# A change to a kernel

A Trainium2 kernel in raw Bass. Each change is traced through the code before it is run; then its result is given, and at the end why.

## The inputs

From the reference program:

~~~python
kernel_name = 'mk_decoder_postln_d1_seqx_r4_299f48'
~~~

The reference program's inputs, by name, type and shape:

~~~text
x: float32 [8, 512, 256]
ctx_1024: float32 [8, 64, 256]
L0_attn_ln_g: float32 [256]
L0_attn_ln_b: float32 [256]
L0_attn_W_in: float32 [1024, 256]
L0_attn_conv_w: float32 [512, 4]
L0_attn_conv_b: float32 [512]
L0_attn_W_x: float32 [48, 512]
L0_attn_W_dt: float32 [512, 16]
L0_attn_dt_bias: float32 [512]
L0_attn_A_log: float32 [512, 16]
L0_attn_D: float32 [512]
L0_attn_W_out: float32 [256, 512]
L0_xattn_Wq: float32 [256, 256]
L0_xattn_Wk: float32 [256, 256]
L0_xattn_Wv: float32 [256, 256]
L0_xattn_gru_wih: float32 [768, 256]
L0_xattn_gru_whh: float32 [768, 256]
L0_xattn_gru_bih: float32 [768]
L0_xattn_gru_bhh: float32 [768]
L0_xattn_slot_norm_w: float32 [256]
L0_xattn_input_norm_w: float32 [256]
L0_ffn_W_fc: float32 [1024, 256]
L0_ffn_W_proj: float32 [256, 1024]
~~~

## The kernel

This version passes the check below. Parts that the changes do not touch are left out, as marked.

~~~python
from contextlib import ExitStack
import numpy as np
import concourse.bass as bass
from concourse import mybir
F32 = mybir.dt.float32
BF16 = mybir.dt.bfloat16
ALU = mybir.AluOpType
ACT = mybir.ActivationFunctionType
AX = mybir.AxisListType
P = 128
BATCH, L, E = 8, 512, 256
DIN, NS, DTR, KC = 512, 16, 16, 4
M = 64
F = 4 * E
NI = 3
ET, DT, FT, TT = E // P, DIN // P, F // P, L // P
BC = 2 * NS
PAIRS = NS // 2
GROUPS = DT * PAIRS
LAG = 2
SCALE = float(E) ** -0.5
LN_EPS, RMS_EPS = 1e-5, 1e-6
BETA, THRESHOLD, STEPS = 0.9, 1.0, 5
HR = 4
DR = 3
HB = 3
Q = 32
def spike_points():
    one, beta = np.float32(THRESHOLD), np.float32(BETA)
    def spikes(y):
        mem, n = np.float32(0.0), 0
        for _ in range(STEPS):
            mem = beta * mem + y - one * np.float32(mem > one)
            n += int(mem > one)
        return n
# ... lines 36 to 43 left out
LN_EXP = "natural_log_exp_and_others"
COLS = {}
# ... lines 46 to 50 left out
NCOLS = _at
COUNTS = """
# ... lines 53 to 55 left out
op_full res_done post_stat post_aggr post_ve post_rs post_norm post_full hT_loaded
c_sq c_ve c_rs c_norm x_full pnT_ready g_ready vw_ready sq_ready lnss_done rsb_done mx_done sc_done ex_done
rz_done cs_eps rc_done an_done trz_ready r_ready z_ready zh_done v1_done n_ready nz_done h_done
xs_done x2_stat x2_aggr x2_ve x2_rs x2_norm x2T_ready
f_full unit_read f_sq fd_full spike x2_kept out_res out_stat out_aggr out_ve out_rs out_shift out_norm
xin_load xres_load ctx_load out_store
""".split()
def decoder_layer(nc, bc_dram, x, ctx_in, cols_d, w_inT, w_xT, w_dtT, w_outT, wq_d, wk_d, wv_d, wihT, whhT, w_fcT, w_prT, out):
    with ExitStack() as ctx:
        def sb(name, shape, dt=F32):
            return ctx.enter_context(nc.sbuf_tensor(name, shape, dt))
        def ps(name, shape):
            return ctx.enter_context(nc.psum_tensor(name, shape, F32))
# ... lines 69 to 72 left out
        whh = sb("whh", [P, ET, 3 * E])
        wvih = sb("wvih", [P, ET, 3 * E])
        mqk = sb("mqk", [P, ET, E])
        w_fc = sb("w_fc", [P, ET, F])
        w_pr = sb("w_pr", [P, FT, E])
        cols = sb("cols", [P, NCOLS])
        neg_a = sb("neg_a", [P, DT * NS])
        half_b = sb("half_b", [P, 6])
        half_d = sb("half_d", [P, DT])
        g_scale = sb("g_scale", [P, ET])
        ident = sb("ident", [P, P])
        ones = sb("ones", [P, M])
        mhalf = sb("mhalf", [P, TT])
        rms_eps = sb("rms_eps", [P, 1])
# ... lines 87 to 96 left out
        xin = sb("xin", [P, TT, E])
# ... lines 98 to 101 left out
        cb = sb("cb", [P, NS, L])
        bb = sb("bb", [P, HB, 2, L])
        x1 = sb("x1", [P, TT, E])
        hT = sb("hT", [P, ET, L])
        x2 = sb("x2", [P, TT, E])
        x2_old = sb("x2_old", [P, TT, E])
        x2T = sb("x2T", [P, ET, L])
        xs = sb("xs", [P, 4, 2 * L])
        tr, tz, zh, nn = (xs[:, j, :] for j in range(4))
        one_z = uth[:].rearrange("p c t -> p (c t)")
        y_sb = sb("y_sb", [P, 2 * L])[:]
        reg_m = sb("reg_m", [P, 4 * L])
# ... lines 114 to 116 left out
        cnt = sb("cnt", [P, 2 * L], BF16)[:]
        st = sb("st", [P, 2 * L])
        sc, rt = st[0:M, 0:L], st[0:M, L:2 * L]
        xn = st[:].rearrange("p (i e) -> p i e", e=E)
        ex = sb("ex", [2 * M, L])
        sums = sb("sums", [2 * M, 2])
        rc = sb("rc", [P, TT])
        gT = sb("gT", [P, ET, M])
        pnT = sb("pnT", [P, ET, M])
        vw = sb("vw", [2 * M, 3 * P])
        ctxt = sb("ctxt", [M, E])
        small = sb("small", [M, 8])
        stats = {n: (sb(f"{n}_st", [P, TT, 6]), sb(f"{n}_mv", [P, TT, 2]), sb(f"{n}_var", [P, TT]),
                     sb(f"{n}_rstd", [P, TT])) for n in ("next", "post", "x2", "out")}
        shift = {n: sb(f"{n}_sh", [P, TT]) for n in ("next", "out")}
        pb = ps("pb", [P, 4, L])
        py = ps("py", [P, L])
        pc = ps("pc", [P, L])
        px = ps("px", [P, 2, L])
        g_banks = (px[:, 0, :], px[:, 1, :], pb[:, 3, :])
        gate_bank = (g_banks[1], g_banks[2], g_banks[0], g_banks[1])
        cand_bank = (g_banks[2], g_banks[0])
        XR = 11
        dt_banks = (pb[:, 0, :], pc[:], py[:], pb[:, 3, :])
        u_banks = (px[:, 0, :], px[:, 1, :], pb[:, 3, :], px[:, 0, :])
        def x2T_bank(e, mamba):
            return (pb[:, 0, :], py[:])[e] if mamba else px[:, e, :]
        def op_bank(i2):
            return pb[:, 1 + i2 // 2, (i2 % 2) * E:(i2 % 2 + 1) * E]
        s = {n: ctx.enter_context(nc.semaphore(n)) for n in COUNTS}
        first_x_in = ctx.enter_context(nc.semaphore("first_x_in"))
        late_weights_in = ctx.enter_context(nc.semaphore("late_weights_in"))
        weights_in = ctx.enter_context(nc.semaphore("weights_in"))
        consts_done = ctx.enter_context(nc.semaphore("consts_done"))
        params_done = ctx.enter_context(nc.semaphore("params_done"))
        setup_full = ctx.enter_context(nc.semaphore("setup_full"))
        setup_copied = ctx.enter_context(nc.semaphore("setup_copied"))
        a_done = ctx.enter_context(nc.semaphore("a_done"))
        arrived = ctx.enter_context(nc.semaphore("arrived"))
        resumed = ctx.enter_context(nc.semaphore("resumed"))
        go = ctx.enter_context(nc.semaphore("go"))
        def col(name, j):
            return cols[:, COLS[name].start + j:COLS[name].start + j + 1]
        def tokens(dram, b):
            return dram[bass.ds(b, 1)].rearrange("a (i p) e -> (a p) i e", p=P)
        wq, wk, wv = (xs[:, 0:2, :].rearrange("p a (b t) -> p (a b) t", b=2)[:, j, :].rearrange("p (k n) -> p k n", k=ET) for j in range(3))
        wih = xs[:, 2:4, :].rearrange("p a t -> p (a t)")[:, 0:ET * 3 * E].rearrange("p (k n) -> p k n", k=ET)
        def pair(half, q):
            return bc_dram[half, 2 * q:2 * q + 2, :].rearrange("n t -> (n t)").partition_broadcast(P)
        def k_rows(w):
            return w.rearrange("(k p) n -> p k n", p=P)
# ... lines 168 to 170 left out
        MERGE_SLOT = 10
        CTX_AT = 4
        ROUNDS_AT = (0, 10, 20)
        GATES_AT = (3, 4, 7, 8)
        UNITS_AT = (9, 11, 12, 13, 14, 15, 16, 17, 19, 20, 22, 23, 24, 25, 27, 28)
        STORE_AT = 11
        block = ctx.enter_context(nc.Block())
        def meet(eng, nxt):
            eng.drain().then_inc(arrived, 1)
            eng.wait_ge(go, nxt)
            eng.sem_inc(resumed, 1)
        def iterations(eng, body):
            for i in range(3):
                body(i, True, i >= 1, i >= 2, False)
            with eng.Fori(3, BATCH) as i:
                body(i, True, True, True, True)
            for i in range(BATCH, BATCH + 3):
                body(i, False, i == BATCH, i <= BATCH + 1, True)
        SLOTS = GROUPS + LAG + 1
        SPIKE_AT = spike_points()
        SPIKE_OPS = STEPS + 1
        UPS = FT // 2
        def chunk_end(g):
            c, r = divmod(g - LAG, PAIRS)
            return c - 1 if 1 <= c <= DT and r == 0 else None
        plan = {}
        ENGINES = ("pe", "act", "dve", "pool")
        def place(position, *steps, on=ENGINES):
            for engine in on:
                plan.setdefault((engine, position), []).extend(steps)
# ... lines 201 to 209 left out
            for position, step in ((("mid", b + 2), ("score", k)), (("mid", b + 3), ("soft", k)), (b + 3, ("recol", k)), (("mid", b + 4), ("renorm", k)),
                                   (("mid", b + 7), ("hold", k))):
                place(position, step, on=("dve",))
            for position, step in ((b + 6, ("keep", k)), (b + 7, ("cand", k))):
                place(position, step, on=("pool",))
        place("start", ("ctx", 0), ("spike", 0), ("ctx_norm",))
        place("head", ("ctx", 1), ("ctx", 2), ("ctx", 3), on=("pe",))
        place("head", ("ctx", 1), on=("act",))
        for n in range(1, SPIKE_OPS):
            place("head", ("spike", n), on=("dve",))
        place(0, ("ctx", 2), ("ctx", 3), ("rest",), on=("act",))
        place(1, ("sp_exp",), on=("act",))
        place(2, ("sp_ln",), on=("act",))
        place(4, ("out_stats",))
# ... lines 224 to 227 left out
        for position, (half, name, j) in zip(UNITS_AT, units):
# ... lines 229 to 249 left out
        SPIKE_STEPS = ("spike", "out_stats", "out_shift", "out_norm")
        FFN_STEPS = ("up", "down", "keep_x2")
        MAMBA_STEPS = ("next_stats", "next_shift", "next_norm", "turn", "u", "conv", "uth", "ugate", "sp_exp", "sp_ln", "dt", "rest", "zed")
# ... lines 253 to 270 left out
        def _(sp_):
# ... lines 272 to 291 left out
            def body(i, mamba, slots, ffn, spikes):
                waits = []
                if mamba:
                    sp_.dma_start(xin[:], tokens(x, (i + 1) % BATCH)).then_inc(s["xin_load"], 16)
                    waits += ["xin_load", "ctx_load"]
                    for g in range(GROUPS):
                        q = g % PAIRS
                        if g >= HB:
                            sp_.wait_ge(s["mul_done"], g - HB + 1)
                        sp_.dma_start(bb[:, g % HB].rearrange("p n t -> p (n t)"), pair(0, q)).then_inc(s[f"b_in{g % HB}"], 16)
                        if g == CTX_AT:
                            if slots:
                                sp_.wait_ge(s["pnT_ready"], 2)
                            sp_.dma_start(ctxt[:], ctx_in[bass.ds(i, 1)].rearrange("a m e -> (a m) e")).then_inc(s["ctx_load"], 16)
                        if g == STORE_AT and spikes:
                            store_out(i)
                        if g < PAIRS:
                            sp_.dma_start(cb[:, 2 * q:2 * q + 2, :].rearrange("p n t -> p (n t)"), pair(1, q)).then_inc(s[f"cb_in{q}"], 16)
                if spikes:
                    if not mamba:
                        store_out(i)
                    waits += ["out_store"]
                if mamba:
                    if slots:
                        sp_.wait_ge(s["h_done"], NI)
                    else:
                        sp_.wait_ge(s["scan_done"], GROUPS)
                    sp_.dma_start(xres, tokens(x, i)).then_inc(s["xres_load"], 16)
                    waits += ["xres_load"]
                    keep_rows()
                for w in waits:
                    sp_.wait_ge(s[w], 16)
                sp_.wait_ge(arrived, 4)
                sp_.sem_clear(range(s[COUNTS[0]].num, s[COUNTS[-1]].num + 1))
                sp_.sem_clear(arrived)
                sp_.sem_inc(go, 1)
            iterations(sp_, body)
        @block.gpsimd
        def _(pool):
            pool.memset(ones[:], 1.0).then_inc(consts_done, 1)
            pool.memset(mhalf[:], -0.5).then_inc(consts_done, 1)
            pool.memset(rms_eps[:], RMS_EPS).then_inc(consts_done, 1)
            pool.memset(ident[:], 0.0).then_inc(consts_done, 1)
            pool.memset(d_a[:, :, :, 0:1], 0.0).then_inc(consts_done, 1)
            pool.wait_ge(consts_done, 5)
            pool.affine_select(out=ident[:], in_=ident[:], compare_op=ALU.not_equal, fill=1.0, base=0,
                               pattern=[[-1, P]], channel_multiplier=1).then_inc(consts_done, 1)
            def rstd(name):
                pool.wait_ge(s[f"{name}_ve"], 1)
                pool.tensor_tensor(stats[name][3][:], stats[name][2][:], mhalf[:], ALU.pow).then_inc(s[f"{name}_rs"], 1)
            rstd("next")
            meet(pool, 1)
            def slot_step(step, k=0, j=0, back=0, ffn=False, spikes=False, mamba=False, slots=False):
                if (step, k) == ("ctx", 0):
                    pool.wait_ge(s["c_ve"], 1)
                    pool.tensor_tensor(small[:, 2:3], small[:, 1:2], mhalf[0:M, 0:1], ALU.pow).then_inc(s["c_rs"], 1)
                elif step == "keep":
                    pool.wait_ge(s["z_ready"], 2 * k + 1)
                    pool.tensor_tensor(zh, tz, hT[:].rearrange("p a t -> p (a t)"), ALU.mult).then_inc(s["zh_done"], 1)
                elif step == "cand":
                    pool.wait_ge(s["n_ready"], ET * (k + 1))
                    pool.wait_ge(s["z_ready"], 2 * k + 2)
                    pool.tensor_tensor(nn, nn, one_z, ALU.mult).then_inc(s["nz_done"], 1)
                    pool.wait_ge(s["nz_done"], k + 1)
                    pool.wait_ge(s["zh_done"], k + 1)
                    pool.tensor_tensor(hT[:].rearrange("p a t -> p (a t)"), nn, zh, ALU.add).then_inc(s["h_done"], 1)
                elif (step, k) == ("final", 1):
                    rstd("x2")
                elif step == "out_stats":
                    rstd("out")
                elif step == "next_stats":
                    rstd("next")
                elif step == "dt":
                    step_size(k)
            def step_size(c):
                pool.wait_ge(s["sp_ln"], c + 1)
                pool.tensor_tensor(dt[:, c], dt[:, c], sp[:, c], ALU.add).then_inc(s["dt_ready"], 1)
            def body(i, mamba, slots, ffn, spikes):
                def filler(position):
                    take("pool", position, slot_step, mamba, slots, ffn, spikes)
                filler("start")
                if mamba:
                    step_size(0)
                for g in range(SLOTS):
                    if mamba and g < GROUPS:
                        q = g % PAIRS
                        pool.wait_ge(s["scan_done"], g + 1)
                        pool.wait_ge(s[f"cb_in{q}"], 16)
                        pool.tensor_tensor(h[:, g % HR], h[:, g % HR], cb[:, 2 * q:2 * q + 2], ALU.mult).then_inc(s["hc_done"], 1)
                    if mamba and chunk_end(g) is not None:
                        c = chunk_end(g)
                        pool.wait_ge(s["ypost_done"], c + 1)
                        pool.tensor_tensor(yv[:, c], yv[:, c], sz[:, c], ALU.mult).then_inc(s["yz_done"], 1)
                    filler(g)
                if mamba:
                    rstd("post")
                meet(pool, i + 2)
            iterations(pool, body)
        @block.tensor
        def _(pe):
            def merge_weights():
                pe.wait_ge(late_weights_in, 16 * len(late_loads))
                for e1 in range(ET):
                    for d in range(ET):
                        mm = pe.matmul(px[:, e1, 0:E], wk[:, d, e1 * P:(e1 + 1) * P], wq[:, d, :], start=(d == 0), stop=(d == ET - 1))
                mm.then_inc(setup_full, 1)
                for e1 in range(ET):
                    pe.wait_ge(setup_copied, e1 + 1)
                    for j in range(2):
                        for d in range(ET):
                            mm = pe.matmul(px[:, j, 0:384], wv[:, d, e1 * P:(e1 + 1) * P], wih[:, d, j * 384:(j + 1) * 384],
                                           start=(d == 0), stop=(d == ET - 1))
                    mm.then_inc(setup_full, 1)
# ... lines 405 to 418 left out
            def x_proj():
                pe.wait_ge(s["u_ready"], DT)
                for c in range(DT):
                    mm = pe.matmul(px[:, 1, :], w_x[:, c], u2[:, c], start=(c == 0), stop=(c == DT - 1))
                mm.then_inc(s["xproj_full"], 1)
# ... lines 424 to 426 left out
            for c in range(DT):
                u_proj(c)
            pe.wait_ge(params_done, 3)
            x_proj()
            meet(pe, 1)
            def slot_step(step, k=0, j=0, back=0, ffn=False, spikes=False, mamba=False, slots=False):
                if step == "ctx":
                    if k == 1:
                        pe.wait_ge(s["c_norm"], 1)
                        for e in range(ET):
                            mm = pe.transpose(px[:, 0, e * M:(e + 1) * M], ctxt[:, e * P:(e + 1) * P], ident[0:M, 0:M])
                        mm.then_inc(s["x_full"], 1)
                    if k == 2:
                        pe.wait_ge(s["pnT_ready"], 2)
                        for e in range(ET):
                            for d in range(ET):
# ... lines 443 to 545 left out
            def out_proj(c):
                for i2 in range(TT):
                    mm = pe.matmul(op_bank(i2), yv[:, c, i2 * P:(i2 + 1) * P], w_out[:, c], start=(c == 0 and i2 % 2 == 0), stop=(c == DT - 1),
                                   skip_group_check=True)
                    if c == DT - 1:
                        mm.then_inc(s["op_full"], 1)
# ... lines 552 to 596 left out
            def body(i, mamba, slots, ffn, spikes):
                def filler(position):
                    take("pe", position, slot_step, mamba, slots, ffn, spikes)
                if mamba:
                    dt_proj()
                filler("start")
                filler("head")
                for g in range(SLOTS):
                    if mamba:
                        if chunk_end(g) is not None:
                            y_back(chunk_end(g), reads_before_slot(g) if ffn else 0)
                        if LAG <= g < GROUPS + LAG:
                            hsum(g - LAG)
                        if g == MERGE_SLOT and not slots:
                            merge_weights()
                    filler(g)
                filler("end")
                if mamba:
                    pe.wait_ge(s["scan_done"], GROUPS)
                    pe.wait_ge(s["yz_done"], DT - 1)
                    for c in range(DT - 1):
                        out_proj(c)
                filler("late")
                if mamba:
                    pe.wait_ge(s["yz_done"], DT)
                    out_proj(DT - 1)
                    x_proj()
                    pe.wait_ge(s["post_norm"], TT)
                    if slots:
                        pe.wait_ge(s["x2T_ready"], ET)
                    for e in range(ET):
                        for i2 in range(TT):
                            mm = pe.transpose((pc, py)[e][:, i2 * P:(i2 + 1) * P], x1[:, i2, e * P:(e + 1) * P], ident[:])
                        mm.then_inc(s["post_full"], 1)
                meet(pe, i + 2)
            iterations(pe, body)
        @block.scalar
        def _(act):
            def merge_weights():
                act.wait_ge(setup_full, 1)
                act.activation(mqk[:], px[:, :, 0:E], ACT.Copy).then_inc(setup_copied, 1)
                for e1 in range(ET):
                    act.wait_ge(setup_full, 2 + e1)
                    act.activation(wvih[:, e1, :].rearrange("p (j n) -> p j n", n=384), px[:, :, 0:384], ACT.Copy).then_inc(setup_copied, 1)
            act.wait_ge(weights_in, 16 * len(loads))
            act.activation(neg_a[:], cols[:, COLS["A_log"]], ACT.Exp).then_inc(a_done, 1)
            def shifted(name, src, dst):
                act.wait_ge(s[f"{name}_shift"], 1)
                for i2 in range(TT):
                    act.activation(dst[:, i2], src[:, i2], ACT.Identity, scale=stats[name][3][:, i2:i2 + 1],
                                   bias=shift[name][:, i2:i2 + 1]).then_inc(s[f"{name}_norm"], 1)
            def next_copies():
                for e in range(ET):
# ... lines 650 to 660 left out
            def keep_bc():
                act.wait_ge(s["xproj_full"], 1)
                act.activation(xp, px[:, 1, :], ACT.Copy).then_inc(s["bc_kept"], 1)
# ... lines 664 to 674 left out
            meet(act, 1)
            def softplus_parts(c):
                act.wait_ge(s["pre_full"], 1 + c)
                act.activation(dt[:, c], dt_banks[c], ACT.Relu, bias=col("dt_bias", c))
                act.activation(sp[:, c], dt_banks[c], ACT.Abs, bias=col("dt_bias", c)).then_inc(s["sp_abs"], 1)
            def slot_step(step, k=0, j=0, back=0, ffn=False, spikes=False, mamba=False, slots=False):
                if step == "rest":
                    softplus_parts(2)
                    softplus_parts(3)
                    return
                if step == "ctx":
                    if k == 0:
                        act.activation(sc[:, 0:E], ctxt[:], ACT.Square, accum_out=small[:, 0:1]).then_inc(s["c_sq"], 1)
                    if k == 1:
                        act.wait_ge(s["x_full"], 1)
                        for e in range(ET):
                            act.activation(pnT[:, e], px[:, 0, e * M:(e + 1) * M], ACT.Copy, scale=col("input_w", e)).then_inc(s["pnT_ready"], 1)
                    if k == 2:
                        act.wait_ge(s["x_full"], 2)
                        for e in range(ET):
                            act.activation(gT[:, e], px[:, 1, e * M:(e + 1) * M], ACT.Copy, scale=g_scale[:, e:e + 1]).then_inc(s["g_ready"], 1)
                    if k == 3:
                        for j in range(2):
# ... lines 698 to 775 left out
            def body(i, mamba, slots, ffn, spikes):
                def filler(position):
                    take("act", position, slot_step, mamba, slots, ffn, spikes)
                filler("start")
                if mamba or slots:
                    act.preload_act_table_set(LN_EXP)
                if mamba:
                    softplus_parts(0)
                    act.wait_ge(s["sp_abs"], 1)
                    act.activation(sp[:, 0], sp[:, 0], ACT.Exp, scale=-1.0).then_inc(s["sp_exp"], 1)
                    act.wait_ge(s["sp_exp"], 1)
                    act.activation(sp[:, 0], sp[:, 0], ACT.Ln, bias=1.0).then_inc(s["sp_ln"], 1)
                    softplus_parts(1)
                filler("head")
                def decay(g):
                    c, n = g // PAIRS, 2 * (g % PAIRS)
                    if g % PAIRS == 0:
                        act.wait_ge(s["dt_ready"], c + 1)
                    if g >= DR:
                        act.wait_ge(s["scan_done"], g - DR + 1)
                    for j in range(2):
                        ins = act.activation(d_a[:, g % DR, j, 1:], dt[:, c, 1:], ACT.Exp, scale=neg_a[:, c * NS + n + j:c * NS + n + j + 1])
                    ins.then_inc(s["da_ready"], 1)
                for g in range(SLOTS):
                    if mamba:
                        if g == 0:
                            decay(0)
                            decay(1)
                        if g + 2 < GROUPS:
                            decay(g + 2)
                        if g > LAG and (g - LAG) % PAIRS == PAIRS - 1:
                            c = (g - LAG) // PAIRS
                            act.wait_ge(s["hsum_done"], PAIRS * (c + 1))
                            act.wait_ge(s["dt_ready"], DT)
                            act.activation(yv[:, c], py[:], ACT.Copy).then_inc(s["yt_ready"], 1)
                        if g == MERGE_SLOT and not slots:
                            merge_weights()
                    filler(g)
                filler("end")
                if mamba:
                    keep_bc()
                    for e in range(ET):
                        act.wait_ge(s["post_full"], e + 1)
                        act.activation(hT[:, e], (pc, py)[e][:], ACT.Copy).then_inc(s["hT_loaded"], 1)
                meet(act, i + 2)
            iterations(act, body)
        @block.vector
        def _(dve):
            def norm_stats(name, src):
                st, mv, var, _ = stats[name]
                for i2 in range(TT):
                    dve.bn_stats(st[:, i2], src[:, i2]).then_inc(s[f"{name}_stat"], 1)
                dve.wait_ge(s[f"{name}_stat"], TT)
                for i2 in range(TT):
                    dve.bn_aggr(mv[:, i2], st[:, i2]).then_inc(s[f"{name}_aggr"], 1)
                dve.wait_ge(s[f"{name}_aggr"], TT)
                dve.tensor_scalar(var[:], mv[:, :, 1], LN_EPS, None, ALU.add).then_inc(s[f"{name}_ve"], 1)
            def norm_apply(name, src, dst):
                _, mv, _, rstd = stats[name]
                dve.wait_ge(s[f"{name}_rs"], 1)
                for i2 in range(TT):
                    dve.tensor_scalar(dst[:, i2], src[:, i2], mv[:, i2, 0:1], rstd[:, i2:i2 + 1], ALU.subtract,
                                      ALU.mult).then_inc(s[f"{name}_norm"], 1)
            def norm_shift(name):
                dve.wait_ge(s[f"{name}_rs"], 1)
# ... lines 841 to 861 left out
            dve.tensor_tensor(half_b[:], cols[:, COLS["bih"]], cols[:, COLS["bhh"]], ALU.add).then_inc(params_done, 1)
# ... lines 863 to 921 left out
                    dve.tensor_scalar(rc[:], px[:, 0, 0:TT], RMS_EPS, None, ALU.add).then_inc(s["cs_eps"], 1)
# ... lines 923 to 926 left out
                    dve.scalar_tensor_tensor(ex[:], ex[:], sums[:, 1:2], px[:, 0, :], ALU.mult, ALU.mult).then_inc(s["an_done"], 1)
# ... lines 928 to 931 left out
                        dve.scalar_tensor_tensor(cand_bank[j2], cand_bank[j2], col("bhh", 4 + j2), tr[:, j2 * L:(j2 + 1) * L], ALU.add,
                                                 ALU.mult).then_inc(s["v1_done"], 1)
# ... lines 934 to 958 left out
            def body(i, mamba, slots, ffn, spikes):
                def filler(position):
                    take("dve", position, slot_step, mamba, slots, ffn, spikes)
                filler("start")
                filler("head")
                def step_input(c):
                    dve.wait_ge(s["dt_ready"], c + 1)
                    dve.tensor_tensor(pb[:, 0, :], dt[:, c], u2[:, c], ALU.mult).then_inc(s["dtu_ready"], 1)
                def mul(g):
                    c = g // PAIRS
                    dve.wait_ge(s[f"b_in{g % HB}"], 16 * (g // HB + 1))
                    if g % PAIRS == 0:
                        dve.wait_ge(s["dtu_ready"], c + 1)
                    if g:
                        dve.wait_ge(s["scan_done"], g)
                    dve.tensor_tensor(pb[:, 1:3, :], bb[:, g % HB], pb[:, 0:1, :].to_broadcast([P, 2, L]),
                                      ALU.mult).then_inc(s["mul_done"], 1)
                def scan(g):
                    dve.wait_ge(s["da_ready"], g + 1)
                    dve.wait_ge(s["mul_done"], g + 1)
                    if g >= HR:
                        dve.wait_ge(s["hsum_done"], g - HR + 1)
                    dve.tensor_tensor_scan(h2[:, g % HR], d_a2[:, g % DR], pb[:, 1:3, :].rearrange("p a t -> p (a t)"), 0.0,
                                           ALU.mult, ALU.add).then_inc(s["scan_done"], 1)
                for g in range(SLOTS):
                    if mamba:
                        if g == 0:
                            step_input(0)
                            mul(0)
                        if g < GROUPS:
                            scan(g)
                    filler(("mid", g))
                    if mamba:
                        if g < GROUPS - PAIRS and g % PAIRS == PAIRS - 1:
                            step_input(g // PAIRS + 1)
                        if g + 1 < GROUPS:
                            mul(g + 1)
                        if chunk_end(g) is not None:
                            c = chunk_end(g)
                            dve.wait_ge(s["yback_full"], c + 1)
                            dve.scalar_tensor_tensor(yv[:, c], u2[:, c], half_d[:, c:c + 1], pc[:], ALU.mult, ALU.add).then_inc(s["ypost_done"], 1)
                        if g == MERGE_SLOT and not slots:
                            dve.wait_ge(late_weights_in, 16 * len(late_loads))
                            dve.tensor_scalar(w_out[:], w_out[:], 0.5, None, ALU.mult)
                    filler(g)
                filler("end")
                if mamba:
                    dve.wait_ge(s["xres_load"], 16)
                    for i2 in range(TT):
                        dve.wait_ge(s["op_full"], 2 * (i2 // 2) + 2)
                        dve.scalar_tensor_tensor(xres[:, i2], xres[:, i2], 2.0, op_bank(i2), ALU.mult, ALU.add).then_inc(s["res_done"], 1)
                    dve.wait_ge(s["res_done"], TT)
                    norm_stats("post", xres)
                filler("post")
                if mamba:
                    norm_apply("post", xres, x1)
                meet(dve, i + 2)
            iterations(dve, body)
def kernel(**inputs):
    import numpy as np
    import concourse.bacc as bacc
    from concourse.bass_utils import run_bass_kernel_spmd
    def rows(a, n):
        a = np.asarray(a).reshape(n, P, -1)
        return a.transpose(1, 0, 2).reshape(P, -1)
# ... lines 1024 to 1042 left out
    args = [nc.dram_tensor(k, a.shape, F32, kind="ExternalInput").ap() for k, a in arrays.items()]
    out = nc.dram_tensor("x_out", (BATCH, L, E), F32, kind="ExternalOutput").ap()
    bc_dram = nc.dram_tensor("bc_rows", (2, NS, L), F32, kind="Internal").ap()
# ... lines 1046 to 1049 left out
~~~

## The check

Each version is built for the chip and then run in the instruction-level simulator with its race detector on. The run must end, and the outputs must be finite and agree with the reference within bounds. A version can fail by a data race, a semaphore race, a deadlock, NaN or inf, wrong values, a read of memory that it has not written, or a refusal by the build. The simulator fills memory that was never written with NaN and refuses most reads of bytes that still belong to an earlier tile.

## Change 1, to the kernel above

~~~diff
--- before.py
+++ after.py
@@ -59,6 +59,10 @@
 xs_done x2_stat x2_aggr x2_ve x2_rs x2_norm x2T_ready
 f_full unit_read f_sq fd_full spike x2_kept out_res out_stat out_aggr out_ve out_rs out_shift out_norm
 xin_load xres_load ctx_load out_store
+""".split()
+LAST = """
+e_up e_relu e_hid e_y e_spike e_res e_stat e_aggr e_var e_rstd e_shift e_norm e_store
+q_hT q_norm q_col q_spread q_gate q_cand_h q_cand_x q_sq q_h q_x2 q_x2T q_copied
 """.split()
 def decoder_layer(nc, bc_dram, x, ctx_in, cols_d, w_inT, w_xT, w_dtT, w_outT, wq_d, wk_d, wv_d, wihT, whhT, w_fcT, w_prT, out):
     with ExitStack() as ctx:
@@ -128,7 +132,7 @@
         small = sb("small", [M, 8])
         stats = {n: (sb(f"{n}_st", [P, TT, 6]), sb(f"{n}_mv", [P, TT, 2]), sb(f"{n}_var", [P, TT]),
                      sb(f"{n}_rstd", [P, TT])) for n in ("next", "post", "x2", "out")}
-        shift = {n: sb(f"{n}_sh", [P, TT]) for n in ("next", "out")}
+        shift = {n: sb(f"{n}_sh", [P, TT]) for n in ("next", "post", "out")}
         pb = ps("pb", [P, 4, L])
         py = ps("py", [P, L])
         pc = ps("pc", [P, L])
@@ -144,6 +148,7 @@
         def op_bank(i2):
             return pb[:, 1 + i2 // 2, (i2 % 2) * E:(i2 % 2 + 1) * E]
         s = {n: ctx.enter_context(nc.semaphore(n)) for n in COUNTS}
+        s.update({n: ctx.enter_context(nc.semaphore(n)) for n in LAST})
         first_x_in = ctx.enter_context(nc.semaphore("first_x_in"))
         late_weights_in = ctx.enter_context(nc.semaphore("late_weights_in"))
         weights_in = ctx.enter_context(nc.semaphore("weights_in"))
@@ -174,18 +179,28 @@
         GATES_AT = (3, 4, 7, 8)
         UNITS_AT = (9, 11, 12, 13, 14, 15, 16, 17, 19, 20, 22, 23, 24, 25, 27, 28)
         STORE_AT = 11
+        hid_last = cb[:, 0:FT, :]
+        y_last = (y_sb, pb[:, 0:2, :].rearrange("p a t -> p (a t)"), pb[:, 2:4, :].rearrange("p a t -> p (a t)"))
+        x2_last = (x2_old, x2, xin)
+        sum_last = (reg_m[:, 0:2 * L], bb[:, 0].rearrange("p n t -> p (n t)"), bb[:, 1].rearrange("p n t -> p (n t)"))
+        out_last = (reg_m[:, 2 * L:4 * L], bb[:, 2].rearrange("p n t -> p (n t)"), dt[:, 0:2, :].rearrange("p c t -> p (c t)"))
+        norm_last = ("out", "next", "post")
+        up_last = (pc, py)
+        cand_last = (pb[:, 2, :], g_banks[2])
+        HALF = TT // 2
+        def blocks(tile, i2):
+            return tile[:, i2 * E:(i2 + 1) * E]
         block = ctx.enter_context(nc.Block())
         def meet(eng, nxt):
             eng.drain().then_inc(arrived, 1)
             eng.wait_ge(go, nxt)
             eng.sem_inc(resumed, 1)
-        def iterations(eng, body):
+        def iterations(eng, body, drain):
             for i in range(3):
                 body(i, True, i >= 1, i >= 2, False)
             with eng.Fori(3, BATCH) as i:
                 body(i, True, True, True, True)
-            for i in range(BATCH, BATCH + 3):
-                body(i, False, i == BATCH, i <= BATCH + 1, True)
+            drain()
         SLOTS = GROUPS + LAG + 1
         SPIKE_AT = spike_points()
         SPIKE_OPS = STEPS + 1
@@ -213,8 +228,8 @@
             for position, step in ((b + 6, ("keep", k)), (b + 7, ("cand", k))):
                 place(position, step, on=("pool",))
         place("start", ("ctx", 0), ("spike", 0), ("ctx_norm",))
-        place("head", ("ctx", 1), ("ctx", 2), ("ctx", 3), on=("pe",))
-        place("head", ("ctx", 1), on=("act",))
+        place("head", ("load",), ("ctx", 1), ("ctx", 2), ("ctx", 3), on=("pe",))
+        place("head", ("load",), ("ctx", 1), on=("act",))
         for n in range(1, SPIKE_OPS):
             place("head", ("spike", n), on=("dve",))
         place(0, ("ctx", 2), ("ctx", 3), ("rest",), on=("act",))
@@ -325,7 +340,14 @@
                 sp_.sem_clear(range(s[COUNTS[0]].num, s[COUNTS[-1]].num + 1))
                 sp_.sem_clear(arrived)
                 sp_.sem_inc(go, 1)
-            iterations(sp_, body)
+            def drain():
+                for r, b in enumerate(range(BATCH - 3, BATCH)):
+                    for half in range(2):
+                        sp_.wait_ge(s["e_norm"], TT * r + HALF * (half + 1))
+                        sp_.dma_start(out[b].rearrange("(i p) e -> p i e", p=P)[:, half * HALF:(half + 1) * HALF],
+                                      out_last[r][:, half * L:(half + 1) * L].rearrange("p (i e) -> p i e", e=E)).then_inc(s["e_store"], 16)
+                sp_.wait_ge(s["e_store"], 16 * 6)
+            iterations(sp_, body, drain)
         @block.gpsimd
         def _(pool):
             pool.memset(ones[:], 1.0).then_inc(consts_done, 1)
@@ -386,7 +408,22 @@
                 if mamba:
                     rstd("post")
                 meet(pool, i + 2)
-            iterations(pool, body)
+            def drain():
+                def rstd_last(r, half):
+                    at = slice(half * HALF, (half + 1) * HALF)
+                    pool.wait_ge(s["e_var"], 2 * r + half + 1)
+                    pool.tensor_tensor(stats[norm_last[r]][3][:, at], stats[norm_last[r]][2][:, at], mhalf[:, at], ALU.pow).then_inc(s["e_rstd"], 1)
+                slot_step("ctx", 0)
+                rstd_last(0, 0)
+                slot_step("keep", 0)
+                rstd_last(0, 1)
+                slot_step("keep", 1)
+                slot_step("keep", 2)
+                rstd("x2")
+                for r in (1, 2):
+                    for half in range(2):
+                        rstd_last(r, half)
+            iterations(pool, body, drain)
         @block.tensor
         def _(pe):
             def merge_weights():
@@ -430,9 +467,16 @@
             x_proj()
             meet(pe, 1)
             def slot_step(step, k=0, j=0, back=0, ffn=False, spikes=False, mamba=False, slots=False):
+                if step == "load":
+                    for e in range(ET):
+                        for i2 in range(TT):
+                            mm = pe.transpose(px[:, e, i2 * P:(i2 + 1) * P], x1[:, i2, e * P:(e + 1) * P], ident[:])
+                        mm.then_inc(s["post_full"], 1)
+                    return
                 if step == "ctx":
                     if k == 1:
                         pe.wait_ge(s["c_norm"], 1)
+                        pe.wait_ge(s["hT_loaded"], ET)
                         for e in range(ET):
                             mm = pe.transpose(px[:, 0, e * M:(e + 1) * M], ctxt[:, e * P:(e + 1) * P], ident[0:M, 0:M])
                         mm.then_inc(s["x_full"], 1)
@@ -621,15 +665,110 @@
                     pe.wait_ge(s["yz_done"], DT)
                     out_proj(DT - 1)
                     x_proj()
-                    pe.wait_ge(s["post_norm"], TT)
-                    if slots:
-                        pe.wait_ge(s["x2T_ready"], ET)
+                meet(pe, i + 2)
+            def drain():
+                def up(r, f):
+                    if f >= 2 or r:
+                        pe.wait_ge(s["e_relu"], FT * r + f - 1)
+                    if r and f == 0:
+                        pe.wait_ge(s["q_copied"], ET)
                     for e in range(ET):
-                        for i2 in range(TT):
-                            mm = pe.transpose((pc, py)[e][:, i2 * P:(i2 + 1) * P], x1[:, i2, e * P:(e + 1) * P], ident[:])
-                        mm.then_inc(s["post_full"], 1)
-                meet(pe, i + 2)
-            iterations(pe, body)
+                        mm = pe.matmul(up_last[f % 2][:], w_fc[:, e, f * P:(f + 1) * P], x2T[:, e], start=(e == 0), stop=(e == ET - 1))
+                    mm.then_inc(s["e_up"], 1)
+                def down(r, i2):
+                    if i2 == 0:
+                        pe.wait_ge(s["e_hid"], FT * (r + 1))
+                    for f in range(FT):
+                        mm = pe.matmul(blocks(y_last[r + 1], i2), hid_last[:, f, i2 * P:(i2 + 1) * P], w_pr[:, f],
+                                       start=(f == 0), stop=(f == FT - 1))
+                    mm.then_inc(s["e_y"], 1)
+                def norms(k):
+                    if k == 0:
+                        pe.wait_ge(s["vw_ready"], 2)
+                    for e in range(ET):
+                        pe.wait_ge(s["q_sq"], ET * k + e + 1)
+                        pe.matmul(px[0:M, 0, :], gT[:, e], hT[:, e], start=(e == 0), stop=(e == ET - 1))
+                        mm = pe.matmul(px[M:2 * M, 0, :], ones[:, 0:M], nn[:, e * L:(e + 1) * L], start=(e == 0), stop=(e == ET - 1))
+                    mm.then_inc(s["q_norm"], 1)
+                def gate_h(k, j):
+                    if j == 0 and k:
+                        pe.wait_ge(s["trz_ready"], 4 * k)
+                    if j == 1 and k:
+                        pe.wait_ge(s["n_ready"], ET * k)
+                    if j >= 2:
+                        pe.wait_ge(s["trz_ready"], 4 * k + j - 1)
+                    for e in range(ET):
+                        pe.matmul(gate_bank[j], whh[:, e, j * P:(j + 1) * P], hT[:, e], start=(e == 0), stop=False)
+                def gate_x(k, j):
+                    rows = slice((j % 2) * M, (j % 2 + 1) * M)
+                    pe.matmul(gate_bank[j], vw[rows, (j // 2) * P:(j // 2 + 1) * P], ex[rows], start=False, stop=True).then_inc(s["q_gate"], 1)
+                def cand_h(k, j):
+                    if j:
+                        pe.wait_ge(s["trz_ready"], 4 * k + 2)
+                    for e in range(ET):
+                        mm = pe.matmul(cand_last[j], whh[:, e, (4 + j) * P:(5 + j) * P], hT[:, e], start=(e == 0), stop=(e == ET - 1))
+                    mm.then_inc(s["q_cand_h"], 1)
+                def cand_x(k, j):
+                    pe.wait_ge(s["v1_done"], ET * k + j + 1)
+                    rows = slice(j * M, (j + 1) * M)
+                    pe.matmul(cand_last[j], vw[rows, 2 * P:3 * P], ex[rows], start=False, stop=True, skip_group_check=True).then_inc(s["q_cand_x"], 1)
+                def colsum(k):
+                    pe.wait_ge(s["ex_done"], 2 * k + 1)
+                    pe.wait_ge(s["rz_done"], k + 1)
+                    for b in range(TT):
+                        mm = pe.matmul(px[:, 0, b:b + 1], ex[0:M, b * P:(b + 1) * P], sums[0:M, 1:2], start=True, stop=True)
+                    mm.then_inc(s["q_col"], 1)
+                def spread(k):
+                    pe.wait_ge(s["rc_done"], k + 1)
+                    for b in range(TT):
+                        mm = pe.matmul(px[:, 0, b * P:(b + 1) * P], rc[:, b:b + 1].to_broadcast([P, P]), ident[:], start=True, stop=True)
+                    mm.then_inc(s["q_spread"], 1)
+                def third(k, fill):
+                    norms(k)
+                    gate_h(k, 0)
+                    gate_h(k, 1)
+                    if k:
+                        fill[0]()
+                    colsum(k)
+                    cand_h(k, 0)
+                    spread(k)
+                    fill[1]()
+                    pe.wait_ge(s["an_done"], k + 1)
+                    gate_x(k, 0)
+                    gate_x(k, 1)
+                    gate_h(k, 2)
+                    gate_x(k, 2)
+                    cand_h(k, 1)
+                    gate_h(k, 3)
+                    gate_x(k, 3)
+                    cand_x(k, 0)
+                    cand_x(k, 1)
+                    fill[2]()
+                slot_step("load")
+                up(0, 0)
+                slot_step("ctx", 1)
+                slot_step("ctx", 2)
+                up(0, 1)
+                slot_step("ctx", 3)
+                third(0, (lambda: None, lambda: None, lambda: (up(0, 2), up(0, 3))))
+                third(1, (lambda: (up(0, 4), up(0, 5)), lambda: None, lambda: (up(0, 6), up(0, 7))))
+                third(2, (lambda: down(0, 0), lambda: down(0, 1), lambda: (down(0, 2), down(0, 3))))
+                pe.wait_ge(s["q_h"], ET * NI)
+                for i2 in range(TT):
+                    for e in range(ET):
+                        o = (i2 % 2) * E + e * P
+                        mm = pe.transpose(px[:, i2 // 2, o:o + P], hT[:, e, i2 * P:(i2 + 1) * P], ident[:])
+                mm.then_inc(s["q_hT"], 1)
+                pe.wait_ge(s["x2_norm"], TT)
+                for e in range(ET):
+                    for i2 in range(TT):
+                        mm = pe.transpose(px[:, e, i2 * P:(i2 + 1) * P], x2_last[2][:, i2, e * P:(e + 1) * P], ident[:])
+                    mm.then_inc(s["q_x2T"], 1)
+                for f in range(FT):
+                    up(1, f)
+                for i2 in range(TT):
+                    down(1, i2)
+            iterations(pe, body, drain)
         @block.scalar
         def _(act):
             def merge_weights():
@@ -678,6 +817,11 @@
                 act.activation(dt[:, c], dt_banks[c], ACT.Relu, bias=col("dt_bias", c))
                 act.activation(sp[:, c], dt_banks[c], ACT.Abs, bias=col("dt_bias", c)).then_inc(s["sp_abs"], 1)
             def slot_step(step, k=0, j=0, back=0, ffn=False, spikes=False, mamba=False, slots=False):
+                if step == "load":
+                    for e in range(ET):
+                        act.wait_ge(s["post_full"], e + 1)
+                        act.activation(hT[:, e], px[:, e, :], ACT.Copy).then_inc(s["hT_loaded"], 1)
+                    return
                 if step == "rest":
                     softplus_parts(2)
                     softplus_parts(3)
@@ -814,11 +958,70 @@
                 filler("end")
                 if mamba:
                     keep_bc()
+                meet(act, i + 2)
+            def drain():
+                def norm_out(r, half):
+                    name = norm_last[r]
+                    act.wait_ge(s["e_shift"], 2 * r + half + 1)
+                    for i2 in range(half * HALF, (half + 1) * HALF):
+                        act.activation(blocks(out_last[r], i2), blocks(sum_last[r], i2), ACT.Identity, scale=stats[name][3][:, i2:i2 + 1],
+                                       bias=shift[name][:, i2:i2 + 1]).then_inc(s["e_norm"], 1)
+                def relu(r, *fs):
+                    for f in fs:
+                        if r and f == 0:
+                            act.wait_ge(s["e_y"], TT * r)
+                        act.wait_ge(s["e_up"], FT * r + f + 1)
+                        act.activation(hid_last[:, f], up_last[f % 2][:], ACT.Relu).then_inc(s["e_relu"], 1)
+                def squares(k):
                     for e in range(ET):
-                        act.wait_ge(s["post_full"], e + 1)
-                        act.activation(hT[:, e], (pc, py)[e][:], ACT.Copy).then_inc(s["hT_loaded"], 1)
-                meet(act, i + 2)
-            iterations(act, body)
+                        if k:
+                            act.wait_ge(s["q_h"], ET * (k - 1) + e + 1)
+                        else:
+                            act.wait_ge(s["hT_loaded"], e + 1)
+                        act.activation(nn[:, e * L:(e + 1) * L], hT[:, e], ACT.Square).then_inc(s["q_sq"], 1)
+                def gate(k, j):
+                    act.wait_ge(s["q_gate"], 4 * k + j + 1)
+                    act.activation(xs[:, j // 2, (j % 2) * L:(j % 2 + 1) * L], gate_bank[j], ACT.Tanh, scale=0.5,
+                                   bias=half_b[:, j:j + 1]).then_inc(s["trz_ready"], 1)
+                act.preload_act_table_set(LN_EXP)
+                slot_step("load")
+                slot_step("ctx", 0)
+                squares(0)
+                slot_step("ctx", 1)
+                relu(0, 0)
+                slot_step("ctx", 2)
+                relu(0, 1)
+                slot_step("ctx", 3)
+                for k in range(NI):
+                    if k:
+                        act.preload_act_table_set(LN_EXP)
+                        squares(k)
+                    act.wait_ge(s["q_norm"], k + 1)
+                    act.activation(rt, px[M:2 * M, 0, :], ACT.Ln, scale=1.0 / E, bias=rms_eps[M:2 * M, :]).then_inc(s["lnss_done"], 1)
+                    act.wait_ge(s["lnss_done"], k + 1)
+                    act.activation(rt, rt, ACT.Exp, scale=-0.5).then_inc(s["rsb_done"], 1)
+                    slot_step("weigh", k)
+                    relu(0, *((), (4, 5), ())[k])
+                    gate(k, 0)
+                    gate(k, 1)
+                    slot_step("reset", k)
+                    gate(k, 2)
+                    gate(k, 3)
+                    slot_step("keep", k)
+                    for j in range(ET):
+                        act.wait_ge(s["q_cand_x"], ET * k + j + 1)
+                        act.activation(nn[:, j * L:(j + 1) * L], cand_last[j], ACT.Tanh, bias=col("bih", 4 + j)).then_inc(s["n_ready"], 1)
+                    relu(0, *((2, 3), (6, 7), ())[k])
+                    if k < 2:
+                        norm_out(0, k)
+                for e in range(ET):
+                    act.wait_ge(s["q_x2T"], e + 1)
+                    act.activation(x2T[:, e], px[:, e, :], ACT.Copy).then_inc(s["q_copied"], 1)
+                relu(1, *range(FT))
+                for r in (1, 2):
+                    for half in range(2):
+                        norm_out(r, half)
+            iterations(act, body, drain)
         @block.vector
         def _(dve):
             def norm_stats(name, src):
@@ -1013,7 +1216,106 @@
                 if mamba:
                     norm_apply("post", xres, x1)
                 meet(dve, i + 2)
-            iterations(dve, body)
+            def drain():
+                def spikes(r, half):
+                    at = slice(half * L, (half + 1) * L)
+                    n0 = SPIKE_OPS * (2 * r + half)
+                    if r:
+                        dve.wait_ge(s["e_y"], TT * (r - 1) + HALF * (half + 1))
+                    if n0:
+                        dve.wait_ge(s["e_spike"], n0)
+                    y, c = y_last[r][:, at], cnt[:, at]
+                    dve.tensor_scalar(c, y, SPIKE_AT[0], None, ALU.is_gt).then_inc(s["e_spike"], 1)
+                    for n in range(1, STEPS):
+                        dve.wait_ge(s["e_spike"], n0 + n)
+                        dve.scalar_tensor_tensor(c, y, SPIKE_AT[n], c, ALU.is_gt, ALU.add).then_inc(s["e_spike"], 1)
+                    dve.wait_ge(s["e_spike"], n0 + STEPS)
+                    dve.scalar_tensor_tensor(sum_last[r][:, at], c, 1.0 / STEPS, x2_last[r][:].rearrange("p i e -> p (i e)")[:, at], ALU.mult,
+                                             ALU.add).then_inc(s["e_spike"], 1)
+                def stats_out(r, half):
+                    st, mv, var, _ = stats[norm_last[r]]
+                    dve.wait_ge(s["e_spike"], SPIKE_OPS * (2 * r + half + 1))
+                    for i2 in range(half * HALF, (half + 1) * HALF):
+                        dve.bn_stats(st[:, i2], blocks(sum_last[r], i2)).then_inc(s["e_stat"], 1)
+                    dve.wait_ge(s["e_stat"], TT * r + HALF * (half + 1))
+                    for i2 in range(half * HALF, (half + 1) * HALF):
+                        dve.bn_aggr(mv[:, i2], st[:, i2]).then_inc(s["e_aggr"], 1)
+                    dve.wait_ge(s["e_aggr"], TT * r + HALF * (half + 1))
+                    dve.tensor_scalar(var[:, half * HALF:(half + 1) * HALF], mv[:, half * HALF:(half + 1) * HALF, 1], LN_EPS, None,
+                                      ALU.add).then_inc(s["e_var"], 1)
+                def shift_out(r, half):
+                    at = slice(half * HALF, (half + 1) * HALF)
+                    dve.wait_ge(s["e_rstd"], 2 * r + half + 1)
+                    dve.scalar_tensor_tensor(shift[norm_last[r]][:, at], stats[norm_last[r]][1][:, at, 0], -1.0, stats[norm_last[r]][3][:, at],
+                                             ALU.mult, ALU.mult).then_inc(s["e_shift"], 1)
+                def hidden(r, f):
+                    dve.wait_ge(s["e_relu"], FT * r + f + 1)
+                    dve.tensor_tensor(hid_last[:, f], hid_last[:, f], hid_last[:, f], ALU.mult).then_inc(s["e_hid"], 1)
+                def recol(k):
+                    dve.wait_ge(s["q_col"], k + 1)
+                    dve.tensor_scalar(rc[:], px[:, 0, 0:TT], RMS_EPS, None, ALU.add).then_inc(s["cs_eps"], 1)
+                    dve.wait_ge(s["cs_eps"], k + 1)
+                    dve.reciprocal(rc[:], rc[:]).then_inc(s["rc_done"], 1)
+                def renorm(k):
+                    dve.wait_ge(s["q_spread"], k + 1)
+                    dve.scalar_tensor_tensor(ex[:], ex[:], sums[:, 1:2], px[:, 0, :], ALU.mult, ALU.mult).then_inc(s["an_done"], 1)
+                def hold(k, j):
+                    dve.wait_ge(s["r_ready"], k + 1)
+                    dve.wait_ge(s["q_cand_h"], ET * k + j + 1)
+                    dve.scalar_tensor_tensor(cand_last[j], cand_last[j], col("bhh", 4 + j), tr[:, j * L:(j + 1) * L], ALU.add,
+                                             ALU.mult).then_inc(s["v1_done"], 1)
+                def update(k, j):
+                    at = slice(j * L, (j + 1) * L)
+                    dve.wait_ge(s["z_ready"], 2 * k + 2)
+                    dve.wait_ge(s["n_ready"], ET * k + j + 1)
+                    dve.tensor_tensor(nn[:, at], nn[:, at], one_z[:, at], ALU.mult).then_inc(s["nz_done"], 1)
+                    dve.wait_ge(s["zh_done"], k + 1)
+                    dve.wait_ge(s["nz_done"], ET * k + j + 1)
+                    dve.tensor_tensor(hT[:, j], nn[:, at], zh[:, at], ALU.add).then_inc(s["q_h"], 1)
+                def third(k, fill):
+                    slot_step("score", k)
+                    fill[0]()
+                    slot_step("soft", k)
+                    recol(k)
+                    fill[1]()
+                    renorm(k)
+                    fill[2]()
+                    hold(k, 0)
+                    hold(k, 1)
+                    fill[3]()
+                    update(k, 0)
+                    update(k, 1)
+                slot_step("ctx", 0)
+                slot_step("ctx_norm")
+                hidden(0, 0)
+                spikes(0, 0)
+                stats_out(0, 0)
+                shift_out(0, 0)
+                hidden(0, 1)
+                third(0, (lambda: None, lambda: None, lambda: spikes(0, 1), lambda: None))
+                third(1, (lambda: (hidden(0, 2), hidden(0, 3)), lambda: stats_out(0, 1), lambda: (shift_out(0, 1), hidden(0, 4), hidden(0, 5)), lambda: None))
+                third(2, (lambda: (hidden(0, 6), hidden(0, 7)), lambda: None, lambda: None, lambda: None))
+                x2v = x2_last[2][:].rearrange("p i e -> p (i e)")
+                dve.wait_ge(s["q_hT"], 1)
+                dve.tensor_tensor(x2v, px[:].rearrange("p a t -> p (a t)"), x1[:].rearrange("p i e -> p (i e)"), ALU.add).then_inc(s["xs_done"], 1)
+                dve.wait_ge(s["xs_done"], 1)
+                norm_stats("x2", x2_last[2])
+                norm_apply("x2", x2_last[2], x2_last[2])
+                spikes(1, 0)
+                for f in range(4):
+                    hidden(1, f)
+                spikes(1, 1)
+                for f in range(4, FT):
+                    hidden(1, f)
+                for half in range(2):
+                    stats_out(1, half)
+                for half in range(2):
+                    shift_out(1, half)
+                for half in range(2):
+                    spikes(2, half)
+                    stats_out(2, half)
+                    shift_out(2, half)
+            iterations(dve, body, drain)
 def kernel(**inputs):
     import numpy as np
     import concourse.bacc as bacc
~~~

### Trace

**Step 1. Hunks in order.**
- `LAST`: 25 new semaphores; `s.update` allocates them after `COUNTS`.
- `shift` gains "post", [128, 4].
- New views: `hid_last` (cb), `y_last` (y_sb, pb 0-1, pb 2-3), `x2_last`, `sum_last`, `out_last` (reg_m, bb, dt), `up_last` (pc, py), `cand_last` (pb 2, pb 3).
- `iterations` takes `drain`; the last three bodies go.
- A "load" step at "head" on pe and act writes px 0-1 and hT, replacing the body-end transposes through pc/py. The `post_norm` and `x2T_ready` waits go; ctx 1 gains an `hT_loaded` wait.
- Five `drain` functions: sync, pool, pe, act, dve.

**Step 2. Clears against the new counters.** `sem_clear(range(s[COUNTS[0]].num, s[COUNTS[-1]].num + 1))` could touch `LAST` only if the numbers interleaved. `LAST` is allocated after the whole of `COUNTS`. The last clear precedes the last `sem_inc(go, 1)`, and each engine passes `meet` before its drain, so `COUNTS` start the drain at 0 and are never cleared again.

**Step 3. The moved load.** The old load waited on `post_norm` within the body. Now x1 is written by `norm_apply("post", xres, x1)`, then dve runs `eng.drain()` and `meet`, and PE reads it in the next body. Is px free there? `x_proj` wrote px 1, and `keep_bc` reads it on act before act's `meet`. The lost `x2T_ready` wait protected py; no transposes go to py at that point any more, and the next `dt_proj` is past the meet.

Body 0 has `slots` False and no x1, body 1 has one. The table in `take` that should skip "load" in body 0 is left out.

**Step 4. Who reads hT now that it arrives inside the body?** PE ctx 1 has `pe.wait_ge(s["hT_loaded"], ET)`, so all later PE work follows both copies and px 0 is free for the ctxt transposes. Act's ctx 1 waits on `x_full`, which follows that PE wait, so a later act read of hT is ordered through PE rather than by queue order. Pool `keep` waits on `z_ready`, downstream of the gates. The round steps of act and dve are left out.

x1 is overwritten only after `op_full`, whose matmuls come after the load in PE order. The Trainium skill states that matmuls start and complete in program order.

**Step 5. Which sample is where.** After body 7: y_sb and x2_old hold sample 5 (FFN of i-2), x2 and x2T sample 6, x1 and ctxt sample 7. `enumerate(range(BATCH - 3, BATCH))` stores r = 0, 1, 2 as 5, 6, 7, while body 7 stores sample 4. xin takes x2 of sample 7; its last DMA is waited through `xin_load` before go.

**Step 6. Shapes.** hid_last uses 8 of cb's 16 rows. Each y, sum and out view is 1024 wide: 2L = TT·E. A `blocks` slice is 256 columns; blocks 0 and 1 fill one bank, so `spikes(1, 0)` waiting e_y >= 2 reads a finished bank. `down` opens its groups one after another, so a later `start` clears bits of a finished group only.

**Step 7. FFN rotation.** `up(0, 2)` waits e_relu >= 1, `up(0, 7)` >= 6, `up(1, 0)` >= 7 (pc's last reader, relu 6), `up(1, 1)` >= 8, `up(1, 7)` >= 14. Hid reuse: `relu(1, 0)` waits e_y >= 4, after all of `down(0)`. `down(1, 0)` waits e_hid >= 16. x2T is overwritten behind q_x2T, later in PE order than every `up(0, f)`; `up(1, 0)` waits q_copied 2.

**Step 8. PSUM in a round.** px 0 goes norms, colsum, spread, gate 2:
- colsum waits `rz_done`, downstream of the score and of act's Ln.
- spread waits `rc_done`.
- gate 2 comes after `an_done`.

px 1: gate 0, then gate 3 behind trz_ready >= 4k+2; round k+1's gate 0 waits 4(k+1). pb 3: gate 1, then cand 1 behind 4k+2; the next gate 1 waits n_ready >= 2(k+1), which also frees pb 2.

Could a `start` wipe the bits of a held candidate? Between `cand_h` and `cand_x` on pb 2 and pb 3 the other PE writes go to pb 0-1, px, pc or py. The Trainium skill says dve writes leave the bits alone, so `start=False` adds to the product held there. The two norms groups share px 0 in different quadrants, which the skill calls independent.

**Step 9. hT and nn.** `update(k, 0)` waits n_ready 2k+1, behind `cand_x(k, 0)`, behind every matmul of the round that reads hT; `zh_done` covers pool's read. `squares(k)` waits q_h 2(k-1)+e+1 before rewriting nn.

**Step 10. Is there a wait cycle?** Round 0: dve's `hidden(0, 1)` needs `relu(0, 1)`, which needs `up(0, 1)`, before ctx 3 on PE. Round 1: PE `up(0, 4)`, `up(0, 5)` need relus 2 and 3 from the end of act's round 0; act relus 4 and 5 come after weigh, which needs norms and dve's score. Dve's `shift_out(0, 1)` needs e_rstd 2; pool is past `keep` 0, and `stats_out(0, 1)` preceded it. Act's `norm_out(0, 1)` follows that shift. Round 2: `down(0, 0)` on PE waits for `hidden(0, 7)`, placed after score 2 and before soft, while colsum waits for soft: a line, no cycle. At the end, act's relu(1) needs only PE, and PE's `down(1)` needs hidden(1), which waits on act alone.

Could a reused step wait on `h_done`, which the drain never raises? Pool's `keep` does not. The bodies of act's weigh, reset and keep, and of dve's score and soft, are left out.

**Step 11. Spikes and norms.** e_spike bases are 0, 6, 12, 18, 24, 30, issued in that order; each call makes 6 increments. e_var, e_rstd and e_shift run 1 to 6, and e_norm reaches 12 in the order the stores expect; the six stores end at 96. The three norms use separate stats tiles.

Does dve read xin in `spikes(2, ...)` with no wait on its own `norm_apply`? Its e_y >= 6 wait is met by `down(1)`, and PE waited `x2_norm` 4 first. `x2v` takes one PSUM and one SBUF input; px flattened is i2·256 + e·128 + column, x1's order.

**Step 12. Storage of outputs.** bb, cb and dt were last used before the meet. reg_m's other views sit in left-out lines; the printed drain names reg_m only through `sum_last[0]` and `out_last[0]`, which are disjoint halves.

**Step 13. Weighing.** No printed line yields a fault. The riskiest new access is the hT write inside a running body, closed by `pe.wait_ge(s["hT_loaded"], ET)` ahead of ctx 1. The residual risk is a hidden wait or alias in the unseen steps, a deadlock before wrong values. The forecast is that the version should pass.

Verdict before the run: it passes the check (chance of passing: 75 in 100).

### Result

The version passed the check.

## Why change 1 passed

A near version failed with a data race:

~~~text
RaceCondition: Single-core race (core 0)
READ(hT) without proper synchronization with prior op WRITE(hT) which is Activation instruction #1333, but this READ is only synchronized with Activation instructions through #1332.
Prior Instruction I-4737 : ACT Activation wait:S[post_full]>=1 out=[dt.float32@hT_set:[[1024, 128], [1, 512]]] in=[dt.float32@px_set:[[1024, 128], [1, 512]], 0, 1, 0] func=ActivationFunctionType.Copy  update:S[hT_loaded]++1
Current Instruction I-4741 : ACT Activation out=[dt.float32@xs_set+3072:[[4096, 128], [1, 512]]] in=[dt.float32@hT_set:[[1024, 128], [1, 512]], 0, 1, 0] func=ActivationFunctionType.Square  update:S[q_sq]++1
~~~

From that version to this one:

~~~diff
--- before.py
+++ after.py
@@ -415,14 +415,13 @@
                     pool.tensor_tensor(stats[norm_last[r]][3][:, at], stats[norm_last[r]][2][:, at], mhalf[:, at], ALU.pow).then_inc(s["e_rstd"], 1)
                 slot_step("ctx", 0)
-                for half in range(2):
-                    rstd_last(0, half)
+                rstd_last(0, 0)
                 slot_step("keep", 0)
+                rstd_last(0, 1)
                 slot_step("keep", 1)
-                for half in range(2):
-                    rstd_last(1, half)
                 slot_step("keep", 2)
                 rstd("x2")
-                for half in range(2):
-                    rstd_last(2, half)
+                for r in (1, 2):
+                    for half in range(2):
+                        rstd_last(r, half)
             iterations(pool, body, drain)
         @block.tensor
@@ -978,4 +977,6 @@
                         if k:
                             act.wait_ge(s["q_h"], ET * (k - 1) + e + 1)
+                        else:
+                            act.wait_ge(s["hT_loaded"], e + 1)
                         act.activation(nn[:, e * L:(e + 1) * L], hT[:, e], ACT.Square).then_inc(s["q_sq"], 1)
                 def gate(k, j):
@@ -1292,6 +1293,6 @@
                 shift_out(0, 0)
                 hidden(0, 1)
-                third(0, (lambda: None, lambda: None, lambda: spikes(0, 1), lambda: (stats_out(0, 1), shift_out(0, 1))))
-                third(1, (lambda: (hidden(0, 2), hidden(0, 3)), lambda: None, lambda: (hidden(0, 4), hidden(0, 5)), lambda: None))
+                third(0, (lambda: None, lambda: None, lambda: spikes(0, 1), lambda: None))
+                third(1, (lambda: (hidden(0, 2), hidden(0, 3)), lambda: stats_out(0, 1), lambda: (shift_out(0, 1), hidden(0, 4), hidden(0, 5)), lambda: None))
                 third(2, (lambda: (hidden(0, 6), hidden(0, 7)), lambda: None, lambda: None, lambda: None))
                 x2v = x2_last[2][:].rearrange("p i e -> p (i e)")
~~~

It could most easily have broken at act's first drain read of hT. `slot_step("load")` copies px into hT on act; after `slot_step("ctx", 0)`, `squares(0)` reads hT on the same engine. The `q_h` wait cannot cover k = 0, because no update has run. The added `else` branch, `act.wait_ge(s["hT_loaded"], e + 1)`, orders each Square behind its own copy.

The near version lacked that branch, and its message names the pair: I-4737, the Copy into hT that increments `hT_loaded`, and I-4741, the Square of the same half with no wait, "only synchronized with Activation instructions through #1332" while the write is #1333. The second hunk adds the missing wait. The other two hunks move pool and dve work, and the message names neither engine. By the printed code the pool hunk also removes a wait cycle that this message does not report: `rstd_last(1, 0)` stood before `slot_step("keep", 2)` on pool, while dve's `stats_out(1, 0)` comes after the update that needs that keep.

Deciding rule, from the message: on ScalarE or VectorE, a later compute instruction that reads what an earlier compute instruction on the same engine wrote needs a wait for the earlier one's completion or an explicit drain between them. The Trainium skill's VectorE page supports it, with stale same-engine reads measured on trn2, a ScalarE accumulator output used as the next `scale` among them; this Copy and Square pair was not run on a chip.

PE is kept behind both copies by `pe.wait_ge(s["hT_loaded"], ET)` in ctx 1.

The trace in hindsight. The forecast was right, but the trace did not name the line that mattered. Step 4 came nearest: it saw the hazard of act reading its own hT copy, yet relied on ctx 1, and `squares(0)` precedes ctx 1 in act's drain.

Step 9, "`squares(k)` waits q_h 2(k-1)+e+1": false for k = 0, where it waits `hT_loaded` e+1.

Step 8, "the other PE writes go to pb 0-1, px, pc or py": in the first candidate's window `gate_x(k, 1)` and `cand_h(k, 1)` also write pb 3, and none goes to pc or py. Pb 2 stays untouched. In the second candidate's window `cand_x(k, 0)` also writes pb 2, but pb 3 stays untouched, so the conclusion survives.

Steps 3, 5, 10 and 12 rested partly on left-out lines; the pass settles for the simulator the doubts about `take`, `h_done` and reg_m's other views.

To carry over. When a load is moved into a drain beside new work, check the first-trip read on the same engine that wrote the buffer: unless an earlier wait or an explicit drain already covers the write, a wait guarded by `if k:` leaves trip 0 needing its own, here on the producer's semaphore.
